# A change to a kernel

A Trainium2 kernel in raw Bass. Each change is traced through the code before it is run; then its result is given, and at the end why.

## The inputs

From the reference program:

~~~python
kernel_name = 'mk_gnn_resnorm_d2_gnn_r32_5546b2'
~~~

The reference program's inputs, by name, type and shape:

~~~text
x: float32 [3125, 128]
src: int32 [53125]
dst: int32 [53125]
edge_type_8: int32 [53125]
L0_gnn_W_w: float32 [8, 128, 128]
L0_gnn_W_al: float32 [8, 128, 128]
L0_gnn_W_ar: float32 [8, 128, 128]
L0_gnn_W_res: float32 [128, 128]
L0_gnn_b_res: float32 [128]
L1_gnn_W1: float32 [128, 128]
L1_gnn_b1: float32 [128]
L1_gnn_g1: float32 [128]
L1_gnn_be1: float32 [128]
L1_gnn_W2: float32 [128, 128]
L1_gnn_b2: float32 [128]
L1_gnn_g2: float32 [128]
L1_gnn_be2: float32 [128]
L1_gnn_W3: float32 [128, 128]
L1_gnn_b3: float32 [128]
~~~

## The kernel

This version passes the check below. Parts that the changes do not touch are left out, as marked.

~~~python
import concourse.bass as bass
from concourse import mybir
from contextlib import ExitStack, contextmanager
import numpy as np
F32 = mybir.dt.float32
F16 = mybir.dt.float16
I32 = mybir.dt.int32
ALU = mybir.AluOpType
ACT = mybir.ActivationFunctionType
AX = mybir.AxisListType
P = 128
N = 3125
F = 128
E = 53125
T = 8
EPS = 1e-5
NB = (N + P - 1) // P
LAST = N - (NB - 1) * P
NPAD = NB * P
KT = (E + P - 1) // P
KG = KT + NB + 1
EB = 4
ER = KT // EB
EW = EB * P
# ... lines 25 to 27 left out
DW = NCH * CH
NOWHERE = 4095
RING = 4
ROUNDS = (NB - 1) // RING
TB = E // N
MARGIN = 5
GW = 16
GB = P // GW
NG = DW // GW
GH = NG // 2
GR = 32
GROWS = 12
GE = GR * GROWS
GT = GE // P
# ... lines 42 to 61 stand in the diff
        k = EB * p + b
        j, i = k // TB, k % TB
        low = i < MARGIN
        base = P * (j - low)
# ... lines 66 to 77 stand in the diff
    def step(self, ins):
        self.n += 1
        ins.then_inc(self.sem, 1)
        self.eng.wait_ge(self.sem, self.at + self.n)
    @contextmanager
    def rounds(self, first, last, per):
        n0 = self.n
        with self.eng.Fori(first, last) as i:
            self.at = (i - first) * per if first else i * per
            yield i
# ... lines 88 to 94 stand in the diff
            return ctx.enter_context(nc.sbuf_tensor(name, shape, dt))
        def sem(name):
            return ctx.enter_context(nc.semaphore(name))
# ... lines 98 to 100 left out
        y_dram = nc.dram_tensor("y_rows", (NPAD, F), F32, kind="Internal").ap()
        x1_dram = nc.dram_tensor("x1_rows", (NPAD, F), F32, kind="Internal").ap()
        packed = nc.dram_tensor("packed_edges", (CROWS, GR), I32, kind="Internal").ap()
        ident = sb("ident", [P, P], F32)
        ident16 = sb("ident16", [P, P], F16)
        ones = sb("ones", [P, P], F32)
        eps = sb("eps", [P, 1], F32)
        iota16 = sb("iota16", [P, KW], F16)
        Wc = sb("Wc", [P, 3, F], F32)
        cols = sb("cols", [P, 7], F32)
        scl = sb("scl", [P, 16], F32)
        row_col = sb("row_col", [P, TB * NB], I32)
        rel_col = sb("rel_col", [P, KT], F32)
        lo_col = sb("lo_col", [P, GT, NG], F16)
        key_col = sb("key_col", [P, GT, NG], F16)
        disC = sb("disC", [P, NB], F32)
        dcc = sb("dcc", [P, NB], F32)
        small = sb("small", [P, 24], F32)
# ... lines 119 to 132 left out
        S = R[:, 0:NPAD]
        disB = R[:, NPAD:2 * NPAD]
        ghl = R[:, 0:TB * 130].bitcast(F16).rearrange("p (t w) -> p t w", w=260)
        at = TB * 130
# ... lines 137 to 140 left out
        A = sb("A", [P, NB, DW], F16)
        Aflat = A[:, :, :].rearrange("p s d -> p (s d)")
        taken = [0]
        def early(n, dt=F32, parts=P):
            a = taken[0]
            taken[0] += n
            assert taken[0] * 2 <= NB * DW
            return Aflat[0:parts, 2 * a:2 * (a + n)].bitcast(dt)
# ... lines 149 to 157 stand in the diff
        e_f = early(4 * EW).rearrange("p (a e) -> p a e", a=4)
        e_tmp = early(EW)
        e_pack = early(EW, I32)
        d_next = early(1)
        n_next = early(2, I32)
        cnt = early(NTHR)
        g_idx = early(2 * GROWS, I32).rearrange("p (h m) -> p h m", h=2)
        g_e = early(2 * GE, I32)
# ... lines 166 to 179 stand in the diff
        onehot_ = early(2 * DW)
        onehot = onehot_.rearrange("p (a d) -> p a d", a=2)
        onehot16 = onehot_.bitcast(F16).rearrange("p (a d) -> p a d", a=4)
# ... lines 183 to 186 left out
        acc = ctx.enter_context(nc.psum_tensor("acc", [P, NCH, 512], F32))
        pst = ctx.enter_context(nc.psum_tensor("pst", [P, 4, P], F32))
        s_const = sem("s_const")
        s_w = sem("s_w")
        s_w1 = sem("s_w1")
        s_e = sem("s_e")
        s_xa = [sem(f"s_xa{h}") for h in range(2)]
        s_ef = sem("s_ef")
        s_et = sem("s_et")
        s_idx = sem("s_idx")
        s_pack = sem("s_pack")
        s_packed = sem("s_packed")
        s_cnt = sem("s_cnt")
        s_off = sem("s_off")
        s_gidx = sem("s_gidx")
        s_gf = sem("s_gf")
        s_gk = sem("s_gk")
        s_gt = sem("s_gt")
        s_gc = sem("s_gc")
        s_viol = sem("s_viol")
        s_vsum = sem("s_vsum")
# ... lines 208 to 221 stand in the diff
        def blk(c):
            return bass.ds(c * P, P)
        def over_blocks(eng, body):
            with eng.Fori(0, ROUNDS) as i:
                for b in range(RING):
                    body(i * RING + b, i, b)
# ... lines 228 to 238 stand in the diff
        g_ga = [sem(f"g_ga{b}") for b in range(2)]
        g_mm = sem("g_mm")
# ... lines 241 to 265 left out
        def agg_pool(pool, q):
            name, k = stages[q]
            rows = table_rows if name == "l0" else y_dram
# ... lines 269 to 276 left out
        def agg_dve(dve, q):
            name, k = stages[q]
            def tiles(i):
                for b in range(2):
                    if name != "deg":
                        if base_g[q] or not isinstance(i, int):
                            dve.wait_ge(g_ga[b], 16 * (base_g[q] // 2) + i * 16)
                        col = row_col if name == "l0" else src_col
# ... lines 285 to 316 left out
        def general_sp(sp):
            for b in range(RING):
                sp.sem_inc(g_st[b], 16)
            def residual(first, l0):
                def body(c, i, b):
                    sp.wait_ge(g_used, first + c + 1)
                    rows = LAST if isinstance(c, int) else P
# ... lines 324 to 329 left out
            def result(stage, dram):
                def body(c, i, b):
                    sp.wait_ge(g_blk, NB * stage + c + 1)
                    rows = LAST if dram is out and isinstance(c, int) else P
                    sp.dma_start(dram[bass.ds(c * P, rows), :], ob[0:rows, b, :]).then_inc(g_st[b], 16)
                return body
            agg_done(sp, 0)
            for first, stage, l0, dram in ((0, 0, True, x1_dram), (NB, 5, False, out)):
                load, put = residual(first, l0), result(stage, dram)
                if stage:
                    for j in range(4):
                        over_blocks(sp, result(j + 1, y_dram))
                    for b in range(RING):
                        sp.wait_ge(g_st[b], 16 * 5 * rounds_of(b) + 16)
                sp.wait_ge(g_used, RING + first)
# ... lines 345 to 347 left out
                over_blocks(sp, both)
            for b in range(RING):
# ... lines 350 to 355 stand in the diff
            nc.gpsimd.iota(iota, pattern=[[1, DW]], base=0, channel_multiplier=0,
                           allow_small_or_imprecise_dtypes=True).then_inc(g_const, 1)
            agg_pool(pool, 1)
            for j in range(4):
                for b in range(RING):
                    pool.wait_ge(g_st[b], 16 * (j + 2) * rounds_of(b) + 16)
                agg_pool(pool, 2 + j)
        def general_act(act):
# ... lines 364 to 367 left out
            def copy_block(stage, func, bias=None, scale=None):
                def body(c, i, b):
                    act.wait_ge(g_tr, NB * stage + c + 1)
                    act.sem_inc(s_pass, 1)
# ... lines 372 to 385 left out
            first = copy_block(1, ACT.Copy)
# ... lines 387 to 419 left out
            first = copy_block(6, ACT.Identity, cols[:, 6:7], 1.0)
# ... lines 421 to 426 left out
        def general_dve(dve):
# ... lines 428 to 433 stand in the diff
            nc.vector.reciprocal(gB, gB).then_inc(g_dis, 1)
            def dis_block(c, i, b):
                dve.wait_ge(g_tr, RING + c + 1)
                nc.vector.tensor_copy(disC[:, bass.ds(c, 1)], pst[:, b % 2, 0:1]).then_inc(g_blk2, 1)
            over_blocks(dve, dis_block)
            agg_dve(dve, 1)
            def norm(c, nv):
                vq.step(nc.vector.bn_stats(bst[:, 0, :], w3t))
                dve.sem_inc(s_pass, 1)
# ... lines 443 to 488 left out
            def fin_block(c, i, b):
                dve.wait_ge(g_tr, RING + NB * 6 + c + 1)
                dve.wait_ge(g_res[b], 32 * rounds_of(b) + 16 * i + 16)
                vq.step(nc.vector.tensor_tensor(w3t, pst[:, b % 2, :], xs[:, b, :], ALU.add))
                dve.sem_inc(g_used, 1)
                norm(c, nvar)
                write_out(c, b, 16 * (5 * rounds_of(b) + i) + 16, NB * 5)
            with vq.rounds(0, ROUNDS, RING * 3) as i:
                for b in range(RING):
# ... lines 498 to 503 stand in the diff
            def dis_block(c, i, b):
                pe.wait_ge(g_hb, c + 1)
                pe.wait_ge(g_blk2, c + 1)
                nc.tensor.transpose(pst[:, b % 2, :], hb[:, b, :], ident[:]).then_inc(g_tr, 1)
# ... lines 508 to 510 left out
            def l0_block(c, i, b):
                pe.wait_ge(g_hb, NB + c + 1)
                nc.tensor.transpose(pst[:, b % 2, :], hb[:, b, :], ident[:]).then_inc(g_tr, 1)
                pe.wait_ge(g_blk, c + 1)
                nc.tensor.transpose(pst[:, 2 + b % 2, :], ob[:, b, :], ident[:]).then_inc(g_tr2, 1)
# ... lines 516 to 525 left out
            def fin_block(c, i, b):
                pe.wait_ge(g_hb, NB * 6 + c + 1)
                pe.wait_ge(g_blk, NB * 5 + c)
                nc.tensor.transpose(pst[:, b % 2, :], hb[:, b, :], ident[:]).then_inc(g_tr, 1)
            over_blocks(pe, fin_block)
        def batch_norm(vq, j):
            vq.step(nc.vector.reciprocal(sd[:, 1:2], sd[:, 0:1]))
# ... lines 533 to 541 stand in the diff
            vq.step(nc.vector.reciprocal(scl[:, at:at + n], scl[:, 8 + at:8 + at + n]))
# ... lines 543 to 612 left out
        def bank(b):
            return b if isinstance(b, int) else bass.ds(b, 1)
        def quick_pool(pool):
            pool.wait_ge(s_idx, 1)
            def gathers(j, first, last):
                for q in range(len(batches(last))):
# ... lines 619 to 621 left out
                    pool.sem_inc(s_pass, 1)
                    a, e = tiles_of(last, q)
                    for i in range(a, e):
                        pool.indirect_dma_start(out=ghl[:, i, 0:2 * F], out_offset=None, in_=table_rows[:, :],
                                                in_offset=bass.IndirectOffsetOnAxis(ap=islot_q[:, i:i + 1], axis=0)
                                                ).then_inc(k_ld[q], 16)
# ... lines 628 to 635 stand in the diff
                sp.dma_start(xs1[0:rows], x[bass.ds(m * P, rows), :]).then_inc(k_ldm, 16)
                sp.dma_start(rs1, res_dram[blk(m), :]).then_inc(k_ldm, 16)
            def store(m):
                sp.wait_ge(k_ob, m + 1)
                sp.dma_start(x1_dram[blk(m), :], ob1).then_inc(k_x1s, 16)
# ... lines 641 to 651 left out
            for g in range(NGR):
# ... lines 653 to 656 left out
                else:
                    sp.dma_start(out[g * 512:N, :], of[0:LAST, g % 2, 0:F]).then_inc(k_out[g % 2], 16)
            for b in range(2):
                sp.wait_ge(k_out[b], 16 * ((NGR + 1 - b) // 2))
# ... lines 661 to 668 stand in the diff
                nc.scalar.activation(w2t, w1t, ACT.Exp).then_inc(k_ex, 1)
            def finish_roots(m):
                act.wait_ge(k_var, m + 1)
                nc.scalar.activation(sd[:, 0:1], mv[:, 0, 1:2], ACT.Sqrt, bias=eps[:], scale=1.0)
                nc.scalar.activation(sd[:, 1:2], small[:, 20:21], ACT.Sqrt).then_inc(k_sq, 1)
            def finish_turn(m):
                act.wait_ge(k_tx, m + 1)
                nc.scalar.copy(hb1, acc[:, 4, 0:F]).then_inc(k_hbx, 1)
            def finish_y(m):
                act.wait_ge(k_y, m + 1)
                act.sem_inc(s_pass, 1)
# ... lines 680 to 709 left out
            for q in range(4):
# ... lines 711 to 713 left out
                def high(g, blocks):
                    act.wait_ge(k_jd, NJ * q + g + 1)
                    act.sem_inc(s_pass, 1)
                    for k, n in enumerate(blocks):
                        v = nc.scalar.activation(Yhl[:, bass.ds(n, 1), 0:F], pst[:, k:k + 1, :], ACT.Copy,
                                                 scale=dcc[:, bass.ds(n, 1)])
                    v.then_inc(k_jh, 1)
# ... lines 721 to 776 left out
        def quick_dve(dve, vq):
# ... lines 778 to 853 left out
            for q in range(4):
# ... lines 855 to 866 left out
                else:
                    if q == 3:
# ... lines 869 to 871 left out
                        vq.step(magnitude(wabs[:], Wc[:, 2, :]))
# ... lines 873 to 879 stand in the diff
                        for k, n in enumerate(blocks):
                            v = stt(Yhl[:, bass.ds(n, 1), F:2 * F].rearrange("p a f -> p (a f)"), pst[:, k, :],
                                    dcc[:, bass.ds(n, 1)], Yhl[:, bass.ds(n, 1), 0:F].rearrange("p a f -> p (a f)"),
                                    ALU.mult, ALU.subtract)
                        v.then_inc(k_jf, 1)
# ... lines 885 to 921 left out
            def rows(g):
# ... lines 923 to 950 left out
        def quick_pe(pe):
# ... lines 952 to 1006 left out
            for q in range(4):
# ... lines 1008 to 1020 left out
                def add(s):
# ... lines 1022 to 1070 left out
                    turn_rows(c - 2)
            for g in range(NCH - 2, NGR):
# ... lines 1073 to 1085 stand in the diff
                at = (1, 0, 2)[j]
                sp.dma_start(e_int[0:ER - 1, at, :], v[0:full].rearrange("(p e) -> p e", e=EW)).then_inc(s_e, 16)
# ... lines 1088 to 1115 stand in the diff
            with sp.Else():
                general_sp(sp)
        @block.gpsimd
        def _(pool):
# ... lines 1120 to 1123 left out
            nc.gpsimd.memset(x_all[:, NB - 1, :], 0.0).then_inc(s_const, 1)
            nc.gpsimd.memset(ident[:], 0.0).then_inc(s_const, 1)
            pool.wait_ge(s_const, 2)
            nc.gpsimd.affine_select(out=ident[:], in_=ident[:], compare_op=ALU.not_equal, fill=1.0, base=0,
                                    pattern=[[-1, P]], channel_multiplier=1).then_inc(s_const, 1)
            nc.gpsimd.memset(ones[:], 1.0)
# ... lines 1130 to 1136 stand in the diff
            nc.gpsimd.memset(src_col[:, KG - 1:KG], 0)
            nc.gpsimd.memset(dst_col[:, KG - 1:KG], float(NOWHERE))
            nc.gpsimd.memset(row_col[:, KT:], 0)
            nc.gpsimd.iota(iota16[:], pattern=[[1, KW]], base=0, channel_multiplier=0,
                           allow_small_or_imprecise_dtypes=True).then_inc(s_const, 1)
            pool.wait_ge(s_gidx, 1)
            pool.wait_ge(s_packed, 32)
            for h in range(2):
                for m in range(GROWS):
                    at = h * GE + m * GR
# ... lines 1147 to 1154 stand in the diff
            with pool.Else():
                general_pool(pool)
        @block.scalar
        def _(act):
            act.dma_start(Ww.rearrange("k (t f) -> k t f", t=T), W_w.rearrange("t k f -> k t f")).then_inc(s_w, 16)
            half = NB // 2
            act.wait_ge(s_const, 1)
            act.dma_start(x_all[:, half:NB - 1, :],
                          x[half * P:(NB - 1) * P, :].rearrange("(c p) f -> p c f", p=P)).then_inc(s_xa[1], 16)
            act.dma_start(x_all[0:LAST, NB - 1, :], x[(NB - 1) * P:N, :]).then_inc(s_xa[1], 16)
# ... lines 1165 to 1201 stand in the diff
            bad = unsorted(act)
            with act.If(bad == 0):
# ... lines 1204 to 1206 left out
        def stt(*a, **k):
            return nc.vector.scalar_tensor_tensor(*a, **k)
        def magnitude(o, i):
            return nc.vector.tensor_scalar(o.bitcast(I32), i.bitcast(I32), 0x7FFFFFFF, None, ALU.bitwise_and)
        @block.vector
        def _(dve):
            vq = Chain(dve, s_vq)
            d, n = e_int[0:ER, 1, :], e_int[0:ER, 0, :]
            ef = e_f[0:ER]
            tmp = e_tmp[0:ER]
            base = cst[0:ER, 8 + NTHR:8 + NTHR + EB]
            top = cst[0:ER, 8 + NTHR + EB:8 + NTHR + 2 * EB]
            def per_tile(v):
                return v.unsqueeze(2).to_broadcast([ER, EB, P])
            def as_tiles(v):
                return v.rearrange("p (b e) -> p b e", b=EB)
            half = NB // 2
# ... lines 1224 to 1282 stand in the diff
            vq.step(nc.vector.tensor_scalar(vall[0:GH, 6:8], small[0:GH, 0:2], float(GE), None, ALU.is_gt))
            vq.step(stt(tmp[:, 0:EW - 1], ef[:, 1, 0:EW - 1], 0.0, ef[:, 1, 1:EW], ALU.add, ALU.is_gt,
                        accum_out=vall[0:ER, 0:1]))
            low(c + 1, 1)
            nc.vector.tensor_tensor(vall[0:ER, 1:2], ef[:, 1, EW - 1:EW], d_next[0:ER], ALU.is_gt)
            nc.vector.tensor_copy(vall[0:ER, 2:3], cnt[0:ER, 0:1])
# ... lines 1289 to 1336 stand in the diff
            with dve.Else():
                general_dve(dve)
# ... lines 1339 to 1357 stand in the diff
                    pe.wait_ge(s_xTs, c)
# ... lines 1359 to 1403 stand in the diff
                                                src_[0:GH, h * GE + e * P:h * GE + (e + 1) * P], ident[0:GH, 0:GH])
# ... lines 1405 to 1414 left out
def kernel(**inputs):
# ... lines 1416 to 1420 left out
    arrays, args = {}, []
    for name in _INS:
        a = _np.ascontiguousarray(inputs[name])
        arrays[f"in_{name}_dram"] = a
        args.append(nc.dram_tensor(f"in_{name}_dram", a.shape, _mybir.dt.from_np(a.dtype), kind="ExternalInput").ap())
# ... lines 1426 to 1431 stand in the diff
    return r.results[0]["out_0_dram"]
~~~

## The check

Each version is built for the chip and then run in the instruction-level simulator with its race detector on. The run must end, and the outputs must be finite and agree with the reference within bounds. A version can fail by a data race, a semaphore race, a deadlock, NaN or inf, wrong values, a read of memory that it has not written, or a refusal by the build. The simulator fills memory that was never written with NaN and refuses most reads of bytes that still belong to an earlier tile. The race detector takes semaphore waits and drains, with what follows from them, as order. Queue order serves between TensorE's matmuls and transposes, except in the row-tile case below; on another engine it does not order a compute instruction's write after an earlier compute instruction's read, whatever the distance. It also counts as data races, when nothing orders them, two engines on one PSUM bank and 32-partition quadrant, reads included; two matmuls from different row tiles of one tiling mode into one bank and quadrant; and two Pool instructions in which different Q7 cores both read or both write the same 16 partitions, the cores being counted from each operand's start partition. A wait on an engine's compute instruction covers its earlier compute instructions. Most reads of SBUF or PSUM bytes last written under another tensor's name are refused, padding included.

## Change 1, to the kernel above

~~~diff
--- before.py
+++ after.py
@@ -42,20 +42,25 @@
 KW = NB * GW
 CROWS = (KT * P + GE) // GR
 NTHR = 9
+GCODE = 1 << 16
+KCODE = 1 << 7
+PAD_EDGE = (NOWHERE // GW) * GCODE
+TR = 3
+TROUNDS = (NB - 1) // TR
 BATCH = [(0, 5), (5, 9), (9, 13), (13, 17)]
 OHS = 6
 AHS = 4
 S1 = 17
 S2 = 21
 def constants():
-    c = np.zeros((P, 8 + NTHR + 3 * EB + (NTHR + 1) * (NG + 1)), np.float32)
+    c = np.zeros((P, 8 + NTHR + 2 * EB), np.float32)
     p = np.arange(ER)
     gb = (p * EW * N) // (E * GW) - 3
     c[:ER, 0] = EW
     c[ER - 1, 0] = ETAIL
     c[:LAST, 3] = 1
     for h in range(2):
-        c[:GH, 1 + h] = GW * (GH * h + np.arange(GH))
+        c[:GH, 1 + h] = GCODE * (GH * h + np.arange(GH))
     for m in range(NTHR):
         c[:ER, 8 + m] = GW * (gb + m)
     for b in range(EB):
@@ -66,12 +71,15 @@
         width = np.where(low | (i >= TB - MARGIN), 2 * P, P)
         c[:ER, 8 + NTHR + b] = base
         c[:ER, 8 + NTHR + EB + b] = np.where(j == NB - 1, NOWHERE, base + width - 1)
-    at = 8 + NTHR + 3 * EB
+    return c
+def window_masks():
+    gb = (np.arange(ER) * EW * N) // (E * GW) - 3
     g = np.arange(NG + 1)
-    for m in range(NTHR):
-        c[:ER, at + m * (NG + 1):at + (m + 1) * (NG + 1)] = g[None] == (gb + m)[:, None]
-    c[:ER, at + NTHR * (NG + 1):] = g[None] >= (gb + NTHR)[:, None]
-    return c
+    m = np.zeros((ER, NTHR + 1, NG + 1), np.float16)
+    for k in range(NTHR):
+        m[:, k] = g[None] == (gb + k)[:, None]
+    m[:, NTHR] = g[None] >= (gb + NTHR)[:, None]
+    return m.reshape(ER, -1)
 class Chain:
     def __init__(self, eng, sem):
         self.eng, self.sem, self.n, self.at = eng, sem, 0, 0
@@ -88,7 +96,7 @@
         assert self.n - n0 == per, (self.n - n0, per)
         self.n = n0 + (last - first) * per
         self.at = 0
-def build(nc, x, src, dst, etype, W_w, W_res, b_res, W1, b1, g1, be1, W2, b2, g2, be2, W3, b3, const, out):
+def build(nc, x, src, dst, etype, W_w, W_res, b_res, W1, b1, g1, be1, W2, b2, g2, be2, W3, b3, const, masks, out):
     ctx = ExitStack()
     with ctx:
         def sb(name, shape, dt):
@@ -149,9 +157,11 @@
         Ww = early(T * F)
         Wres = early(F)
         bres = early(F)
-        Wmax = early(F)
-        wtmp = early(F)
-        cst = early(8 + NTHR + 3 * EB + (NTHR + 1) * (NG + 1))
+        bounds = early(1 + F)
+        wtmp = early(3 * F)
+        cst = early(8 + NTHR + 2 * EB)
+        mask16 = early((NTHR + 1) * (NG + 1) // 2)[0:ER].bitcast(F16)
+        cnt16 = early((NTHR + 1) // 2)[0:ER].bitcast(F16)
         x_all = early(NB * F).rearrange("p (c f) -> p c f", f=F)
         g_m = early(GROWS, I32)
         e_int = early(3 * EW, I32).rearrange("p (a e) -> p a e", a=3)
@@ -166,14 +176,15 @@
         g_t = early(2 * GE, I32)
         g_a = early(2 * GE)
         g_b = early(2 * GE)
-        g_c = early(2 * GE)
+        t_src = early(EW, I32)
+        t_dst = early(EW, I32)
         off_i = early(6, I32)
         src_col = early(KG, I32)
         dst_col = early(KG)
         xs = early(RING * F).rearrange("p (a f) -> p a f", f=F)
         hb = early(RING * F).rearrange("p (a f) -> p a f", f=F)
-        trow = early(RING * T * F).bitcast(F16).rearrange("p (a t f) -> p a t f", a=RING, t=T)
-        rrow = early(RING * F).rearrange("p (a f) -> p a f", a=RING)
+        trow = early(TR * T * F).bitcast(F16).rearrange("p (a t f) -> p a t f", a=TR, t=T)
+        rrow = early(TR * F).rearrange("p (a f) -> p a f", a=TR)
         rs = early(RING * F).rearrange("p (a f) -> p a f", f=F)
         ob = early(RING * F).rearrange("p (a f) -> p a f", f=F)
         iota = early(DW)
@@ -208,14 +219,14 @@
         s_flag = sem("s_flag")
         s_bnd = sem("s_bnd")
         s_bnp = sem("s_bnp")
-        s_xin = [sem(f"s_xin{b}") for b in range(RING)]
+        s_xin = [sem(f"s_xin{b}") for b in range(TR)]
         s_scl = sem("s_scl")
         s_xt = sem("s_xt")
         s_xTs = sem("s_xTs")
         s_mm1 = sem("s_mm1")
         s_thi = sem("s_thi")
         s_tlo = sem("s_tlo")
-        s_tw = [sem(f"s_tw{b}") for b in range(RING)]
+        s_tw = [sem(f"s_tw{b}") for b in range(TR)]
         s_vq = sem("s_vq")
         s_pass = sem("s_pass")
         block = ctx.enter_context(nc.Block())
@@ -228,11 +239,15 @@
             body(NB - 1, ROUNDS, 0)
         def rounds_of(b):
             return ROUNDS + (b == 0)
+        def table_stored(b):
+            return 32 * (TROUNDS + (b == 0)) + 32
         def chunk(c):
             return bass.ds(c * CH, CH)
         def unsorted(eng):
             eng.wait_ge(s_flag, 1)
             return eng.value_load(flag[0:1, 0:1], min_val=0, max_val=1)
+        g_et = sem("g_et")
+        g_col = sem("g_col")
         g_const = sem("g_const")
         g_isl = sem("g_isl")
         g_oh = sem("g_oh")
@@ -350,6 +365,7 @@
                 sp.wait_ge(g_st[b], 16 * 6 * rounds_of(b) + 16)
         def general_pool(pool):
             pool.wait_ge(s_idx, 1)
+            pool.wait_ge(g_col, 1)
             nc.gpsimd.memset(zero, 0.0)
             nc.gpsimd.memset(gB, 1.0)
             nc.gpsimd.memset(gS, 0.0)
@@ -428,6 +444,11 @@
             vq = Chain(dve, g_vq)
             dve.sem_inc(g_used, RING)
             dve.sem_inc(g_blk2, 1)
+            dve.wait_ge(g_et, 1)
+            for j, col in enumerate((src_col, dst_col)):
+                v = nc.vector.tensor_copy(col[:, 0:KT].rearrange("q (p b) -> q b p", b=EB),
+                                          acc[:, j, 0:KT].rearrange("q (b p) -> q b p", b=EB))
+            v.then_inc(g_col, 1)
             dve.wait_ge(g_const, 1)
             agg_dve(dve, 0)
             dve.wait_ge(g_drain, NCH)
@@ -498,6 +519,12 @@
                     fin_block(i * RING + b, i, b)
             fin_block(NB - 1, ROUNDS, 0)
         def general_pe(pe):
+            for j in range(2):
+                for b in range(EB):
+                    m = nc.tensor.transpose(acc[:, j, b * ER:(b + 1) * ER], e_f[0:ER, j, b * P:(b + 1) * P],
+                                            ident[0:ER, 0:ER])
+            m.then_inc(g_et, 1)
+            pe.wait_ge(g_col, 1)
             pe.wait_ge(g_const, 1)
             agg_pe(pe, 0)
             pe.sem_inc(g_tr, RING)
@@ -533,9 +560,11 @@
             vq.step(nc.vector.tensor_tensor(gs[:, 0:1], sd[:, 1:2], cols[:, 3 * j + 1:3 * j + 2], ALU.mult))
             vq.step(nc.vector.tensor_tensor(sd[:, 1:2], mv[:, 0, 0:1], gs[:, 0:1], ALU.mult))
             return nc.vector.tensor_tensor(gs[:, 1:2], cols[:, 3 * j + 2:3 * j + 3], sd[:, 1:2], ALU.subtract)
-        def nc_scale(vq, rows, at, n):
+        def power_scale(vq, rows, at, n, times=None):
             b = small[:, 12:12 + n]
             vq.step(nc.vector.reduce_max(b, rows, axis=AX.X))
+            if times is not None:
+                vq.step(nc.vector.tensor_scalar(b, b, times, None, ALU.mult))
             vq.step(nc.vector.tensor_scalar(b, b, 1e-30, None, ALU.max))
             vq.step(nc.vector.tensor_scalar(b.bitcast(I32), b.bitcast(I32), 0x7F800000, None, ALU.bitwise_and))
             vq.step(nc.vector.tensor_scalar(scl[:, 8 + at:8 + at + n], b, 2.0 ** -14, None, ALU.mult))
@@ -628,8 +657,8 @@
             over_rounds(pool, gathers)
         def quick_sp(sp):
             sp.sem_inc(k_x1s, 16)
-            for b in range(RING):
-                sp.wait_ge(s_tw[b], 32 * rounds_of(b) + 32)
+            for b in range(TR):
+                sp.wait_ge(s_tw[b], table_stored(b))
             def load(m):
                 sp.wait_ge(k_used, m + 1)
                 rows = LAST if isinstance(m, int) and m == NB - 1 else P
@@ -661,8 +690,8 @@
         def quick_act(act):
             for a, e in BATCH:
                 nc.scalar.copy(islot_q[:, a:e], row_col[:, a:e]).then_inc(k_ix, 1)
-            for b in range(RING):
-                act.wait_ge(s_tw[b], 32 * rounds_of(b) + 32)
+            for b in range(TR):
+                act.wait_ge(s_tw[b], table_stored(b))
             act.wait_ge(k_start, 1)
             def finish_exp(m):
                 act.wait_ge(k_z, m + 1)
@@ -873,7 +902,7 @@
                         nc.vector.tensor_scalar(wabs[:], wabs[:], small[:, 16:17], 1.01, ALU.mult,
                                                 ALU.mult).then_inc(k_mx, 1)
                         dve.wait_ge(k_mx, 2)
-                        nc_scale(vq, pst[:, 3:4, :], 4, 1)
+                        power_scale(vq, pst[:, 3:4, :], 4, 1)
                     nc.vector.tensor_scalar(dcc[:], disC[:], scl[:, q + 1:q + 2], None, ALU.mult).then_inc(k_dcc, 1)
                     def low(g, blocks):
                         dve.wait_ge(k_jh, NJ * (q - 1) + g + 1)
@@ -1073,13 +1102,16 @@
                 turn_rows(g)
         @block.sync
         def _(sp):
-            for b in range(RING):
+            for b in range(TR):
                 sp.sem_inc(s_tw[b], 32)
             half = NB // 2
             def load_x(c, count, b):
                 rows = LAST if isinstance(c, int) and c == NB - 1 else P
                 sp.dma_start(xs[0:rows, b, :], x[bass.ds(c * P, rows), :]).then_inc(s_xin[b], 16)
+            load_x(0, 0, 0)
             sp.dma_start(x_all[:, 0:half, :], x[0:half * P, :].rearrange("(c p) f -> p c f", p=P)).then_inc(s_xa[0], 16)
+            for b in range(1, TR):
+                load_x(b, 0, b)
             sp.wait_ge(s_const, 1)
             full = (ER - 1) * EW
             for j, v in enumerate((dst, src, etype)):
@@ -1088,28 +1120,30 @@
                 sp.dma_start(e_int[ER - 1:ER, at, 0:ETAIL], v[full:E].rearrange("(a e) -> a e", a=1)).then_inc(s_e, 16)
             sp.dma_start(n_next[0:ER - 2, :], dst[EW:full].rearrange("(p e) -> p e", e=EW)[:, 0:2]).then_inc(s_e, 16)
             sp.dma_start(n_next[ER - 2:ER - 1, :], dst[full:full + 2].rearrange("(p e) -> p e", e=2)).then_inc(s_e, 16)
-            for b in range(RING):
-                load_x(b, 0, b)
-            sp.wait_ge(s_pack, 1)
-            rows = KT * P // GR
-            sp.dma_start(packed[0:rows, :].rearrange("(p r) e -> p (r e)", r=EW // GR), e_pack[0:ER, :]).then_inc(s_packed, 16)
-            sp.dma_start(packed[rows:CROWS, :], g_t[0:CROWS - rows, 0:GR]).then_inc(s_packed, 16)
             def store(c, i, b):
                 sp.wait_ge(s_thi, c + 1)
                 sp.dma_start(res_dram[blk(c), :], rrow[:, b, :]).then_inc(s_tw[b], 16)
                 sp.wait_ge(s_tlo, c + 1)
                 sp.dma_start(table[blk(c), :], trow[:, b, :, :].rearrange("p t f -> p (t f)")).then_inc(s_tw[b], 16)
-            with sp.Fori(0, ROUNDS - 1) as i:
-                for b in range(RING):
-                    sp.wait_ge(s_xTs, i * RING + b + 1)
-                    load_x((i + 1) * RING + b, i + 1, b)
-                    store(i * RING + b, i, b)
-            for b in range(RING):
+            def in_and_out(first, last):
+                with sp.Fori(first, last) as i:
+                    for b in range(TR):
+                        sp.wait_ge(s_xTs, i * TR + b + 1)
+                        load_x((i + 1) * TR + b, i + 1, b)
+                        store(i * TR + b, i, b)
+            in_and_out(0, 2)
+            sp.wait_ge(s_const, 4)
+            sp.wait_ge(s_pack, 1)
+            rows = KT * P // GR
+            sp.dma_start(packed[0:rows, :].rearrange("(p r) e -> p (r e)", r=EW // GR), e_pack[0:ER, :]).then_inc(s_packed, 16)
+            sp.dma_start(packed[rows:CROWS, :], g_t[0:CROWS - rows, 0:GR]).then_inc(s_packed, 16)
+            in_and_out(2, TROUNDS - 1)
+            for b in range(TR):
                 if b == 0:
-                    sp.wait_ge(s_xTs, NB - RING)
-                    load_x(NB - 1, ROUNDS, 0)
-                store((ROUNDS - 1) * RING + b, ROUNDS - 1, b)
-            store(NB - 1, ROUNDS, 0)
+                    sp.wait_ge(s_xTs, NB - TR)
+                    load_x(NB - 1, TROUNDS, 0)
+                store((TROUNDS - 1) * TR + b, TROUNDS - 1, b)
+            store(NB - 1, TROUNDS, 0)
             bad = unsorted(sp)
             with sp.If(bad == 0):
                 quick_sp(sp)
@@ -1130,7 +1164,7 @@
             nc.gpsimd.memset(eps[:], EPS)
             nc.gpsimd.memset(vall[:], 0.0)
             nc.gpsimd.iota(g_m, pattern=[[1, GROWS]], base=0, channel_multiplier=0)
-            nc.gpsimd.memset(g_t[:], NOWHERE * 4096)
+            nc.gpsimd.memset(g_t[:], PAD_EDGE)
             nc.gpsimd.iota(src_col[:, KT:KT + NB], pattern=[[P, NB]], base=0, channel_multiplier=1)
             nc.gpsimd.iota(dst_col[:, KT:KT + NB], pattern=[[P, NB]], base=0, channel_multiplier=1,
                            allow_small_or_imprecise_dtypes=True)
@@ -1147,8 +1181,8 @@
                     pool.indirect_dma_start(out=g_e[0:GH, at:at + GR], out_offset=None, in_=packed[:, :],
                                             in_offset=bass.IndirectOffsetOnAxis(ap=g_idx[0:GH, h, m:m + 1], axis=0)
                                             ).then_inc(s_gf, 16)
-            for b in range(RING):
-                pool.wait_ge(s_tw[b], 32 * rounds_of(b) + 32)
+            for b in range(TR):
+                pool.wait_ge(s_tw[b], table_stored(b))
             bad = unsorted(pool)
             with pool.If(bad == 0):
                 quick_pool(pool)
@@ -1165,37 +1199,43 @@
             act.dma_start(Wres, W_res).then_inc(s_w, 16)
             act.dma_start(bres[0:1, :], b_res.rearrange("(a f) -> a f", a=1)).then_inc(s_w, 16)
             act.dma_start(cst, const).then_inc(s_w, 16)
+            act.dma_start(mask16, masks).then_inc(s_w, 16)
             for j, w in enumerate((W1, W2, W3)):
                 act.dma_start(Wc[:, j, :], w).then_inc(s_w1, 16)
             for j, v in enumerate((b1, g1, be1, b2, g2, be2, b3)):
                 act.dma_start(cols[:, j:j + 1], v.rearrange("(f a) -> f a", a=1)).then_inc(s_w1, 16)
-            act.wait_ge(s_et, 1)
-            for j, col in enumerate((src_col, dst_col, row_col, rel_col)):
-                v = nc.scalar.copy(col[:, 0:KT].rearrange("q (p b) -> q b p", b=EB),
-                                   acc[:, j, 0:KT].rearrange("q (b p) -> q b p", b=EB))
-            v.then_inc(s_idx, 1)
             def turned(c, b):
                 act.wait_ge(s_xt, c + 1)
                 nc.scalar.copy(hb[:, b, :], pst[:, b, :]).then_inc(s_xTs, 1)
             def high(c, i, b):
                 act.wait_ge(s_mm1, c + 1)
                 act.wait_ge(s_tw[b], 32 * i + 32)
-                k = 3 * (b % 2)
-                nc.scalar.copy(rrow[:, b, :], acc[:, k + 2, 0:F])
+                nc.scalar.copy(rrow[:, b, :], acc[:, 6, 0:F])
                 nc.scalar.activation(trow[:, b, :, 0:F],
-                                     acc[:, k:k + 2, :].rearrange("p a (u f) -> p (a u) f", f=F), ACT.Copy,
+                                     acc[:, 2 * b:2 * b + 2, :].rearrange("p a (u f) -> p (a u) f", f=F), ACT.Copy,
                                      scale=scl[:, 0:1]).then_inc(s_thi, 1)
             turned(0, 0)
+            turned(1, 1)
             act.wait_ge(s_scl, 1)
-            with act.Fori(0, ROUNDS) as i:
-                for b in range(RING):
-                    c = i * RING + b
-                    turned(c + 1, (b + 1) % RING)
+            high(0, 0, 0)
+            turned(2, 2)
+            high(1, 0, 1)
+            turned(3, 0)
+            high(2, 0, 2)
+            with act.Fori(1, TROUNDS) as i:
+                for b in range(TR):
+                    c = i * TR + b
+                    turned(c + 1, (b + 1) % TR)
                     high(c, i, b)
-            high(NB - 1, ROUNDS, 0)
+            high(NB - 1, TROUNDS, 0)
+            act.wait_ge(s_et, 1)
+            for j, col in enumerate((row_col, rel_col)):
+                v = nc.scalar.copy(col[:, 0:KT].rearrange("q (p b) -> q b p", b=EB),
+                                   acc[:, 2 + j, 0:KT].rearrange("q (b p) -> q b p", b=EB))
+            v.then_inc(s_idx, 1)
             act.wait_ge(s_gt, 1)
             for h in range(2):
-                for col, bank in ((key_col, h), (lo_col, 2 + h)):
+                for col, bank in ((key_col, 4 + h), (lo_col, h)):
                     v = nc.scalar.copy(col[:, :, h * GH:(h + 1) * GH],
                                        acc[:, bank, 0:GT * GH].rearrange("p (e g) -> p e g", e=GT))
             v.then_inc(s_gc, 1)
@@ -1224,59 +1264,68 @@
             dve.wait_ge(s_xa[0], 16)
             nc.vector.tensor_reduce(small[:, 3:4], x_all[:, 0:half, :].rearrange("p c f -> p (c f)"), AX.X, ALU.max,
                                     apply_absolute_value=True)
-            dve.wait_ge(s_const, 4)
-            dve.wait_ge(s_e, 16 * 8)
-            stt(e_pack[0:ER], d, 4096.0, n, ALU.mult, ALU.add).then_inc(s_pack, 1)
-            nc.vector.tensor_copy(ef[:, 0, :], n)
-            vq.step(nc.vector.tensor_copy(ef[:, 1, :], d))
-            dve.wait_ge(s_w, 16 * 4)
-            stt(ef[:, 2, :], n, float(T), e_int[0:ER, 2, :], ALU.mult, ALU.add)
-            nc.vector.tensor_tensor(as_tiles(ef[:, 3, :]), as_tiles(ef[:, 1, :]), per_tile(base),
-                                    ALU.subtract).then_inc(s_ef, 1)
             dve.wait_ge(s_xa[1], 32)
             vq.step(nc.vector.tensor_reduce(small[:, 4:5], x_all[:, half:NB, :].rearrange("p c f -> p (c f)"), AX.X,
                                             ALU.max, apply_absolute_value=True))
-            nc.vector.tensor_tensor(small[:, 3:4], small[:, 3:4], small[:, 4:5], ALU.max).then_inc(s_bnd, 1)
-            nc.vector.tensor_reduce(Wmax, Ww.rearrange("k (t f) -> k f t", t=T), AX.X, ALU.max,
-                                    apply_absolute_value=True)
+            nc.vector.tensor_tensor(bounds[:, 0:1], small[:, 3:4], small[:, 4:5], ALU.max)
+            dve.wait_ge(s_w, 16 * 5)
+            nc.vector.tensor_reduce(bounds[:, 1:1 + F], Ww.rearrange("k (t f) -> k f t", t=T), AX.X, ALU.max,
+                                    apply_absolute_value=True).then_inc(s_bnd, 1)
+            dve.wait_ge(s_const, 4)
+            dve.wait_ge(s_e, 16 * 8)
+            nc.vector.tensor_copy(ef[:, 0, :], n)
+            vq.step(nc.vector.tensor_copy(ef[:, 1, :], d))
+            dve.wait_ge(s_bnp, 1)
+            vq.step(nc.vector.tensor_copy(small[:, 5:6], acc[:, 5, 0:1]))
+            power_scale(vq, acc[:, 5:6, 1:1 + F], 0, 1, small[:, 5:6])
+            dve.sem_inc(s_scl, 1)
             def threshold(m):
                 return nc.vector.tensor_scalar(tmp, ef[:, 1, :], cst[0:ER, 8 + m:9 + m], None, ALU.is_lt, ALU.add,
                                                accum_out=cnt[0:ER, m:m + 1])
-            vq.step(threshold(0))
-            dve.wait_ge(s_bnp, 1)
-            vq.step(nc.vector.reduce_max(small[0:1, 4:5], acc[0:1, 6, 8:8 + P], axis=AX.X))
-            dve.sem_inc(s_bnd, 1)
-            vq.step(threshold(1))
-            dve.wait_ge(s_bnp, 2)
-            vq.step(nc.vector.tensor_copy(small[:, 5:6], acc[:, 6, 4:5]))
-            nc.vector.tensor_scalar(wtmp, Wmax, small[:, 5:6], None, ALU.mult).then_inc(s_bnd, 1)
-            vq.step(threshold(2))
-            dve.wait_ge(s_bnp, 3)
-            nc_scale(vq, acc[:, 6:7, 0:F], 0, 1)
-            dve.sem_inc(s_scl, 1)
             def low(c, b):
                 dve.wait_ge(s_thi, c + 1)
-                k = 3 * (b % 2)
-                stt(trow[:, b, :, F:2 * F], acc[:, k:k + 2, :].rearrange("p a (u f) -> p (a u) f", f=F),
+                stt(trow[:, b, :, F:2 * F], acc[:, 2 * b:2 * b + 2, :].rearrange("p a (u f) -> p (a u) f", f=F),
                     scl[:, 0:1], trow[:, b, :, 0:F], ALU.mult, ALU.subtract).then_inc(s_tlo, 1)
-            for m in range(3, NTHR - 1):
-                vq.step(threshold(m))
-            threshold(NTHR - 1).then_inc(s_cnt, 1)
-            for b in range(RING):
-                low(b, b)
+            vq.step(threshold(0))
+            low(0, 0)
+            vq.step(threshold(1))
+            vq.step(threshold(2))
+            low(1, 1)
+            vq.step(threshold(3))
+            vq.step(threshold(4))
+            low(2, 2)
+            vq.step(threshold(5))
+            vq.step(threshold(6))
+            low(3, 0)
+            vq.step(threshold(7))
+            vq.step(threshold(8))
+            nc.vector.tensor_copy(cnt16[:, 0:NTHR], cnt[0:ER])
+            nc.vector.tensor_copy(cnt16[:, NTHR:NTHR + 1], cst[0:ER, 0:1]).then_inc(s_cnt, 1)
+            low(4, 1)
+            nc.vector.tensor_scalar(t_src[0:ER], n, 7, None, ALU.logical_shift_right)
+            vq.step(nc.vector.tensor_scalar(t_dst[0:ER], d, 4, None, ALU.logical_shift_right))
+            low(5, 2)
+            vq.step(stt(e_pack[0:ER], t_src[0:ER], float(GW * KCODE - P), n, ALU.mult, ALU.add))
+            vq.step(stt(e_pack[0:ER], d, float(KCODE), e_pack[0:ER], ALU.mult, ALU.add))
+            low(6, 0)
+            stt(e_pack[0:ER], t_dst[0:ER], float(GCODE - GW * KCODE), e_pack[0:ER], ALU.mult,
+                ALU.add).then_inc(s_pack, 1)
+            low(7, 1)
             dve.wait_ge(s_off, 1)
-            dve.wait_ge(s_cnt, 1)
-            vq.step(nc.vector.tensor_copy(off_i[0:GH, 0:4], acc[0:GH, 6, 0:4]))
+            vq.step(nc.vector.tensor_copy(off_i[0:GH, 0:4], acc[0:GH, 5, 0:4]))
             vq.step(nc.vector.tensor_scalar(off_i[0:GH, 0:2], off_i[0:GH, 0:2], 5, None, ALU.logical_shift_right))
             for h in range(2):
                 v = nc.vector.tensor_tensor(g_idx[0:GH, h, :], g_m[0:GH, :],
                                             off_i[0:GH, h:h + 1].to_broadcast([GH, GROWS]), ALU.add)
             v.then_inc(s_gidx, 1)
+            low(8, 2)
+            nc.vector.tensor_tensor(as_tiles(ef[:, 3, :]), as_tiles(ef[:, 1, :]), per_tile(base), ALU.subtract)
+            stt(ef[:, 2, :], n, float(T), e_int[0:ER, 2, :], ALU.mult, ALU.add).then_inc(s_ef, 1)
             stt(small[0:GH, 0:2], off_i[0:GH, 0:2], -float(GR), off_i[0:GH, 2:4], ALU.mult, ALU.add)
-            with dve.Fori(1, ROUNDS - 2) as i:
-                for b in range(RING):
-                    low(i * RING + b, b)
-            c = (ROUNDS - 2) * RING
+            with dve.Fori(3, TROUNDS - 2) as i:
+                for b in range(TR):
+                    low(i * TR + b, b)
+            c = (TROUNDS - 2) * TR
             low(c, 0)
             nc.vector.tensor_copy(valid[:], cst[:, 3:4])
             vq.step(nc.vector.tensor_copy(d_next[0:ER], n_next[0:ER, 0:1]))
@@ -1289,48 +1338,41 @@
             nc.vector.tensor_tensor(vall[0:ER, 3:4], cst[0:ER, 0:1], cnt[0:ER, NTHR - 1:NTHR], ALU.subtract)
             vq.step(stt(as_tiles(tmp), as_tiles(ef[:, 1, :]), 0.0, per_tile(base), ALU.add, ALU.is_lt,
                         accum_out=vall[0:ER, 4:5]))
+            low(c + 2, 2)
             vq.step(stt(as_tiles(tmp), as_tiles(ef[:, 1, :]), 0.0, per_tile(top), ALU.add, ALU.is_gt,
                         accum_out=vall[0:ER, 5:6]))
-            low(c + 2, 2)
             nc.vector.reduce_sum(small[:, 2:3], vall[:], axis=AX.X).then_inc(s_viol, 1)
+            c += TR
+            low(c, 0)
             dve.wait_ge(s_w1, 16 * 10)
-            magnitude(e_f[:, 0, F:4 * F], Wc[:, :, :].rearrange("p j f -> p (j f)"))
+            magnitude(wtmp[:], Wc[:, :, :].rearrange("p j f -> p (j f)"))
             for j in range(2):
                 magnitude(small[:, 6 + j:7 + j], cols[:, 3 * j + 1:3 * j + 2])
                 v = magnitude(small[:, 8 + j:9 + j], cols[:, 3 * j + 2:3 * j + 3])
             vq.step(v)
             vq.step(stt(small[:, 10:12], small[:, 6:8], 1.01 * N ** 0.5, small[:, 8:10], ALU.mult, ALU.add))
-            nc.vector.tensor_scalar(e_f[:, 0, F:2 * F], e_f[:, 0, F:2 * F], 1.01 * F ** 0.5, None, ALU.mult)
+            nc.vector.tensor_scalar(wtmp[:, 0:F], wtmp[:, 0:F], 1.01 * F ** 0.5, None, ALU.mult)
             for j in range(2):
-                w = e_f[:, 0, (2 + j) * F:(3 + j) * F]
+                w = wtmp[:, (1 + j) * F:(2 + j) * F]
                 v = nc.vector.tensor_scalar(w, w, small[:, 10 + j:11 + j], None, ALU.mult)
             v.then_inc(s_bnd, 1)
-            low(c + 3, 3)
-            e, t, a, b, cc = g_e[0:GH], g_t[0:GH], g_a[0:GH], g_b[0:GH], g_c[0:GH]
-            c += RING
-            low(c, 0)
+            low(c + 1, 1)
+            e, t = g_e[0:GH], g_t[0:GH]
             dve.wait_ge(s_gf, 16 * 2 * GROWS)
-            vq.step(nc.vector.tensor_scalar(t, e, 12, None, ALU.logical_shift_right))
+            nc.vector.tensor_scalar(t, e, P - 1, None, ALU.bitwise_and)
             for h in range(2):
-                v = nc.vector.tensor_scalar(a[:, h * GE:(h + 1) * GE], t[:, h * GE:(h + 1) * GE],
-                                            cst[0:GH, 1 + h:2 + h], None, ALU.subtract)
+                half_ = slice(h * GE, (h + 1) * GE)
+                v = nc.vector.tensor_scalar(e[:, half_], e[:, half_], cst[0:GH, 1 + h:2 + h], None, ALU.subtract)
             vq.step(v)
-            low(c + 1, 1)
-            vq.step(nc.vector.tensor_scalar(b, a, float(GW), None, ALU.is_ge))
-            nc.vector.tensor_scalar(cc, a, 0.0, float(GW - 1), ALU.max, ALU.min)
-            vq.step(nc.vector.tensor_scalar(t, e, 4095, 7, ALU.bitwise_and, ALU.logical_shift_right))
             low(c + 2, 2)
-            vq.step(stt(b, a, 0.0, b, ALU.is_lt, ALU.add))
-            vq.step(stt(cc, b, 1024.0, cc, ALU.mult, ALU.add))
-            low(c + 3, 3)
-            vq.step(stt(a, t, float(GW), cc, ALU.mult, ALU.add))
-            vq.step(nc.vector.tensor_scalar(t, e, P - 1, None, ALU.bitwise_and))
-            nc.vector.tensor_copy(b, t).then_inc(s_gk, 1)
+            vq.step(nc.vector.tensor_scalar(e, e, 7, None, ALU.arith_shift_right))
+            nc.vector.tensor_copy(g_a[0:GH], e)
+            nc.vector.tensor_copy(g_b[0:GH], t).then_inc(s_gk, 1)
             low(NB - 1, 0)
             dve.wait_ge(s_vsum, 1)
             nc.vector.tensor_scalar(flag[:], acc[:, 6, 4:5], 1.0, None, ALU.min).then_inc(s_flag, 1)
-            dve.wait_ge(s_bnp, 4)
-            nc_scale(vq, pst[:, 0:3, :], 1, 3)
+            dve.wait_ge(s_bnp, 2)
+            power_scale(vq, pst[:, 0:3, :], 1, 3)
             bad = unsorted(dve)
             with dve.If(bad == 0):
                 quick_dve(dve, vq)
@@ -1339,19 +1381,6 @@
         @block.tensor
         def _(pe):
             pe.wait_ge(s_const, 4)
-            pe.wait_ge(s_ef, 1)
-            for j in range(4):
-                for b in range(EB):
-                    m = nc.tensor.transpose(acc[:, j, b * ER:(b + 1) * ER], e_f[0:ER, j, b * P:(b + 1) * P],
-                                            ident[0:ER, 0:ER])
-            m.then_inc(s_et, 1)
-            pe.wait_ge(s_bnd, 1)
-            nc.tensor.transpose(acc[0:1, 6, 8:8 + P], small[:, 3:4], ident[:]).then_inc(s_bnp, 1)
-            pe.wait_ge(s_bnd, 2)
-            nc.tensor.matmul(acc[:, 6, 4:5], ones[0:1, :], small[0:1, 4:5], start=True, stop=True).then_inc(s_bnp, 1)
-            pe.wait_ge(s_bnd, 3)
-            nc.tensor.matmul(acc[:, 6, 0:F], ones[:], wtmp, start=True, stop=True).then_inc(s_bnp, 1)
-            pe.wait_ge(s_w, 16 * 4)
             def turn(c, count, b):
                 pe.wait_ge(s_xin[b], 16 * count + 16)
                 if not isinstance(c, int) or c:
@@ -1359,45 +1388,67 @@
                 nc.tensor.transpose(pst[:, b, :], xs[:, b, :], ident[:]).then_inc(s_xt, 1)
             def products(c, b):
                 pe.wait_ge(s_xTs, c + 1)
-                if not isinstance(c, int) or c >= 2:
-                    pe.wait_ge(s_tlo, c - 1)
-                k = 3 * (b % 2)
+                if not isinstance(c, int) or c >= 3:
+                    pe.wait_ge(s_tlo, c - 2)
                 for h in range(2):
-                    nc.tensor.matmul(acc[:, k + h, 0:512], hb[:, b, :], Ww[:, h * 512:(h + 1) * 512], start=True,
+                    nc.tensor.matmul(acc[:, 2 * b + h, 0:512], hb[:, b, :], Ww[:, h * 512:(h + 1) * 512], start=True,
                                      stop=True)
-                nc.tensor.matmul(acc[:, k + 2, 0:F], hb[:, b, :], Wres, start=True, stop=False)
-                nc.tensor.matmul(acc[:, k + 2, 0:F], ones[0:1, :], bres[0:1, :], start=False,
-                                 stop=True).then_inc(s_mm1, 1)
-            def table_round(i):
-                for b in range(RING):
-                    turn(i * RING + b + 1, i + (b + 1) // RING, (b + 1) % RING)
-                    products(i * RING + b, b)
-            pe.wait_ge(s_idx, 1)
+                if not isinstance(c, int) or c >= 1:
+                    pe.wait_ge(s_thi, c)
+                nc.tensor.matmul(acc[:, 6, 0:F], hb[:, b, :], Wres, start=True, stop=False)
+                nc.tensor.matmul(acc[:, 6, 0:F], ones[0:1, :], bres[0:1, :], start=False, stop=True).then_inc(s_mm1, 1)
+            def turn_next(i, b):
+                turn(i * TR + b + 1, i + (b + 1) // TR, (b + 1) % TR)
+            pe.wait_ge(s_w, 16 * 5)
             turn(0, 0, 0)
-            table_round(0)
+            turn_next(0, 0)
+            products(0, 0)
+            pe.wait_ge(s_bnd, 1)
+            nc.tensor.matmul(acc[:, 5, 0:1 + F], ones[:], bounds[:], start=True, stop=True).then_inc(s_bnp, 1)
+            turn_next(0, 1)
+            products(1, 1)
+            pe.wait_ge(s_scl, 1)
+            turn_next(0, 2)
+            products(2, 2)
+            for b in range(TR):
+                turn_next(1, b)
+                products(TR + b, b)
+            for b in range(2):
+                turn_next(2, b)
+                products(2 * TR + b, b)
+            pe.wait_ge(s_tlo, 2 * TR)
             pe.wait_ge(s_cnt, 1)
-            pe.wait_ge(s_scl, 1)
-            at = 8 + NTHR + 3 * EB
             for j in range(4):
                 h, nxt = j % 2, j // 2
                 for m in range(NTHR + 1):
-                    a = at + m * (NG + 1) + h * GH + nxt
-                    rhs = cnt[0:ER, m:m + 1] if m < NTHR else cst[0:ER, 0:1]
-                    v = nc.tensor.matmul(acc[0:GH, 6, j:j + 1], cst[0:ER, a:a + GH], rhs, start=(m == 0),
+                    a = m * (NG + 1) + h * GH + nxt
+                    v = nc.tensor.matmul(acc[0:GH, 5, j:j + 1], mask16[:, a:a + GH], cnt16[:, m:m + 1], start=(m == 0),
                                          stop=(m == NTHR))
             v.then_inc(s_off, 1)
-            with pe.Fori(1, ROUNDS) as i:
-                table_round(i)
+            turn_next(2, 2)
+            pe.wait_ge(s_gidx, 1)
+            products(3 * TR - 1, 2)
+            with pe.Fori(3, TROUNDS) as i:
+                for b in range(TR):
+                    turn_next(i, b)
+                    products(i * TR + b, b)
             products(NB - 1, 0)
-            pe.wait_ge(s_xTs, NB)
-            pe.wait_ge(s_bnd, 4)
-            nc.tensor.matmul(pst[:, 0:3, :].rearrange("p q f -> p (q f)"), ones[:], e_f[:, 0, F:4 * F], start=True,
+            pe.wait_ge(s_ef, 1)
+            pe.wait_ge(s_tlo, NB - 2)
+            for j in range(2):
+                for b in range(EB):
+                    v = nc.tensor.transpose(acc[:, 2 + j, b * ER:(b + 1) * ER], e_f[0:ER, 2 + j, b * P:(b + 1) * P],
+                                            ident[0:ER, 0:ER])
+            v.then_inc(s_et, 1)
+            pe.wait_ge(s_viol, 1)
+            pe.wait_ge(s_thi, NB)
+            nc.tensor.matmul(acc[:, 6, 4:5], ones[:], small[:, 2:3], start=True, stop=True).then_inc(s_vsum, 1)
+            pe.wait_ge(s_bnd, 2)
+            nc.tensor.matmul(pst[:, 0:3, :].rearrange("p q f -> p (q f)"), ones[:], wtmp[:], start=True,
                              stop=True).then_inc(s_bnp, 1)
-            pe.wait_ge(s_viol, 1)
-            nc.tensor.matmul(acc[:, 6, 4:5], ones[:], small[:, 2:3], start=True, stop=True).then_inc(s_vsum, 1)
             pe.wait_ge(s_gk, 1)
             pe.wait_ge(s_tlo, NB)
-            for src_, bank in ((g_a, 0), (g_b, 2)):
+            for src_, bank in ((g_a, 4), (g_b, 0)):
                 for h in range(2):
                     for e in range(GT):
                         v = nc.tensor.transpose(acc[:, bank + h, e * GH:(e + 1) * GH],
@@ -1426,6 +1477,9 @@
     c = constants()
     arrays["const_dram"] = c
     args.append(nc.dram_tensor("const_dram", c.shape, _mybir.dt.float32, kind="ExternalInput").ap())
+    m = window_masks()
+    arrays["masks_dram"] = m
+    args.append(nc.dram_tensor("masks_dram", m.shape, _mybir.dt.float16, kind="ExternalInput").ap())
     args.append(nc.dram_tensor("out_0_dram", (N, F), _mybir.dt.float32, kind="ExternalOutput").ap())
     build(nc, *args)
     r = _run(nc, [arrays], core_ids=[0])
~~~

### Trace

1. The hunks in order.
- Constants: GCODE = 65536, KCODE = 128, PAD_EDGE = 255·65536, TR = 3, TROUNDS = 8. `cst` shrinks to 25 columns, and the masks become a float16 input.
- Allocations: `bounds` (129 words), `mask16`, `cnt16`, `t_src` and `t_dst` appear, and `wtmp` grows to 384. `g_c` goes. `trow` and `rrow` drop to 3 slots.
- Semaphores: `s_xin` and `s_tw` become 3 wide; `g_et` and `g_col` are new.
- General path: it now transposes and copies `src_col` and `dst_col` itself.
- `power_scale` gains `times`.
- SP: loads and stores go in rounds of 3, with the packed stores after two rounds.
- Pool: pad value and table waits.
- ACT: `high` reads banks 2b, 2b+1 and 6. The index copies move to the end, and the key banks become 4+h and h.
- DVE: bounds come first, thresholds interleave with `low`, and there is a new edge code and a new key computation.
- PE: bounds in bank 5, offsets in bank 5, the table pipeline three deep, and late transposes.

2. Do the table rounds cover 25 blocks? NB = 25, so 8·3 = 24 blocks and block 24 takes b = 0. SP's `in_and_out(0, 2)` loads 3..8 and stores 0..5. `in_and_out(2, 7)` loads 9..23 and stores 6..20. The tail loads 24 and stores 21..24. `table_stored(0)` = 32·9+32 = 320, which is the initial 32 plus nine pairs of 16. For b = 1 it is 288. The counts agree.

3. Can the new order deadlock? PE runs turn 0, turn 1, products 0, then waits `s_bnd` 1 and issues the bounds matmul. DVE reaches `s_bnd` with only x and weights loaded. ACT does `turned(0)` and `turned(1)` before waiting `s_scl`, so turn 2 (`s_xTs` ≥ 2) proceeds. Products 1 waits `s_thi` ≥ 1, which needs `s_scl`, which needs `s_bnp` 1, already issued.

In the middle, PE does turn 8 and products 7, then waits `s_tlo` ≥ 6 and `s_cnt`. Turn 9 needs load 9, which SP issues only after `s_pack`. DVE raises `s_pack` after `low(6, 0)`, which needs `high(6)`: products 6 is done, and `s_tw[0]` ≥ 96 is met by stores 0 and 3. `s_gidx` needs `low(7, 1)` and `s_off`, both ahead of turn 9. The cycle does not close. At the end PE waits `s_ef` and `s_tlo` ≥ 23; `low(22, 1)` stands before DVE's `s_gf` wait. Every wait has its producer ahead.

4. Are PSUM banks shared by two engines at once? Block c uses banks 2b and 2b+1. Products c waits `s_tlo` ≥ c−2, that is `low(c-3)`, the last reader of that pair. Bank 6 is rewritten only after `s_thi` ≥ c, when `high(c-1)` has finished its earlier copy too.

Bank 5 first holds the bounds. DVE's reads end inside `vq.step` before `dve.sem_inc(s_scl, 1)`, and PE waits `s_scl` before products 2. It then holds the offsets: `s_tlo` ≥ 6 means `low(5, 2)` is done, and `s_gidx` precedes products 8. The late transposes into banks 2 and 3 wait `s_tlo` ≥ 23, that is block 22. Banks 4, 5, 0 and 1 wait `s_tlo` ≥ 25. `pst` is written for `wtmp` after `s_thi` ≥ 25, past ACT's `turned(24)`. PSUM is ordered.

5. Are the SBUF slots reused safely? `hb[b]` for block c+1 is written after ACT has done `high(c-1)`, whose `s_mm1` wait covers products c−2. `xs[b]` is reloaded after `s_xTs` ≥ c+1. `trow` and `rrow` wait on `s_tw[b]`. These hold.

6. Is x_all's padding ordered, now that DVE reads it before `s_const` 4? ACT waits `s_const` 1 before its x_all DMAs, and DVE waits `s_xa[1]` 32. The order follows transitively from Pool's memset.

7. Is the looser bound harmful? Column 0 of bank 5 is a sum of per-partition maxima, so it is at least the maximum and the scale only shrinks. A float16 high and low pair keeps enough bits, since the loss is at most about seven binades. It costs no visible accuracy.

8. Is the offset matmul legal? `mask16` and `cnt16` are both float16, K = 104. Counts are at most 512, exact in float16. The four groups in bank 5 run one after another in separate columns. `s_w` now has five DMAs, and the waits read 16·5.

9. Is the edge code exact? `t_src`·1920 + n gives (n & 127) + (n >> 7)·2048. Adding 128·d and t_dst·63488 gives (d >> 4)·65536 + (d & 15)·128 besides. For d = 3124 it stays near 12.8 million, and the pad 16,711,680 is below 2^24. The Trainium skill's VectorE page says integers go through fp32, exact only below 2^24, so the sums hold. After subtracting the group and shifting by 7, the key is 0..399 for the own group and at least 512 or negative otherwise. Sorted windows and pads stay far below float16's 65504.

10. Does each step of the new key code on DVE have its wait? The lines are:
`nc.vector.tensor_scalar(t, e, P - 1, None, ALU.bitwise_and)`
then, for h = 0 and 1,
`v = nc.vector.tensor_scalar(e[:, half_], e[:, half_], cst[0:GH, 1 + h:2 + h], None, ALU.subtract)`
and only then `vq.step(v)`.

The first instruction reads all of `g_e[0:GH]`, 768 words per partition. The h = 0 instruction writes words 0..383 of the same bytes, and h = 1 writes 384..767. No semaphore increment hangs on the first, and no wait or drain stands between. Only queue order on VectorE separates the earlier read from the write, and the check says that does not order a write after an earlier read.

Could another wait cover it? `dve.wait_ge(s_gf, 16 * 2 * GROWS)` stands before the read, and `vq.step(v)` comes after the writes. Nothing falls between. The removed code wrote its result into `a` and left `e` alone, so the in-place form is what creates the pair.

11. Is this reached on every run? The lines stand in the vector block before `unsorted(dve)`, outside any branch, so both paths execute them. Remaining key lines: the shift in place follows `vq.step(v)`, and the copies to `g_a` and `g_b` follow another step. The earlier pack steps follow a step wherever they depend on one another, and the `tmp` rewrites are each stepped.

12. Other new reads: `g_t` is overwritten after `s_gf`, which follows `s_packed`, so SP's read of the pad rows is ordered. The general path's columns come after `g_et` and `g_col`; `e_f` planes 0 and 1 are no longer overwritten by the weight bounds.

13. Weighing: deadlock, banks, values and space close. The unordered in-place subtraction over `g_e` right behind the mask read is met on every schedule. The forecast is a data race on `g_e` between two VectorE instructions.

Verdict before the run: it fails with a data race (chance of passing: 6 in 100).

### Result

The version failed with a data race.

~~~text
RaceCondition: Single-core race (core 0)
WRITE(A) without proper synchronization with prior op READ(A) which is DVE instruction #79, but this WRITE is only synchronized with DVE instructions through #74.
Prior Instruction I-2665 : DVE TensorScalarPtr wait:S[s_gf]>=384 out=[dt.int32@A_set+11432:[[39200, 98], [1, 768]]] in=[dt.int32@A_set+10664:[[39200, 98], [1, 768]], 127] op0=AluOpType.bitwise_and reverse0=False op1=AluOpType.bypass reverse1=False apply_transpose=False is_tensor_scalar_addr=False is_scalar_tensor_tensor=False is_tensor_tensor_scan=False negate_second_output=False 
Current Instruction I-2666 : DVE TensorScalarPtr out=[dt.int32@A_set+10664:[[39200, 98], [1, 384]]] in=[dt.int32@A_set+10664:[[39200, 98], [1, 384]], dt.float32@A_set+1794:[[39200, 98], [1, 1]]] op0=AluOpType.subtract reverse0=False op1=AluOpType.bypass reverse1=False apply_transpose=False is_tensor_scalar_addr=False is_scalar_tensor_tensor=False is_tensor_tensor_scan=False negate_second_output=False 
~~~

## Trying a fix

Step 10 found this fault. I-2665 is the mask read of 768 words at `A_set+10664`; I-2666 is the h = 0 subtraction over its first 384. The write is ordered only through DVE #74, the read being #79. Stepping the read is needed. ACT also lost its order behind the index copies, formerly had through PE's `s_idx` wait.

~~~diff
--- before.py
+++ after.py
@@ -1240,4 +1240,5 @@
                                        acc[:, bank, 0:GT * GH].rearrange("p (e g) -> p e g", e=GT))
             v.then_inc(s_gc, 1)
+            act.wait_ge(s_idx, 1)
             bad = unsorted(act)
             with act.If(bad == 0):
@@ -1360,5 +1361,5 @@
             e, t = g_e[0:GH], g_t[0:GH]
             dve.wait_ge(s_gf, 16 * 2 * GROWS)
-            nc.vector.tensor_scalar(t, e, P - 1, None, ALU.bitwise_and)
+            vq.step(nc.vector.tensor_scalar(t, e, P - 1, None, ALU.bitwise_and))
             for h in range(2):
                 half_ = slice(h * GE, (h + 1) * GE)
@@ -1374,4 +1375,5 @@
             dve.wait_ge(s_bnp, 2)
             power_scale(vq, pst[:, 0:3, :], 1, 3)
+            dve.wait_ge(s_idx, 1)
             bad = unsorted(dve)
             with dve.If(bad == 0):
~~~

The stepped mask completes before either half of `g_e` is overwritten, and the chain counts the extra step itself. The two `s_idx` waits order `row_col` and `rel_col` for their readers; their producer needs only `s_et` and the finished table blocks, so no cycle arises. The remaining risk is in left-out quick-path lines, where the moved key banks or late copies may meet another unordered access that the first race hid. Chance of passing: 77 in 100.

The patched version passed the check.

The pass confirms that stepping the mask read cures the race: the in-place subtraction now waits for it. The patched version was not run on a chip. No run tested the `s_idx` waits alone. The ACT wait orders the printed `row_col` read in `quick_act`; the DVE wait rests on a guess at left-out `rel_col` readers and may be extra order.

## Why change 1 failed

The rule is the check's own: outside TensorE, queue order does not order a compute instruction's write after an earlier compute instruction's read. Before the change no line of the key computation wrote `g_e`, so no write there followed a read of it.

A second rule bears on the index copies: a later read on ACT of what ACT wrote needs a wait as well.

Harm on a chip is not settled. The Trainium skill's VectorE page measures stale data for an unwaited read after a write, and says an instruction that is not held starts before the pipe has emptied; a write after a read is a different case.

The trace in hindsight. Step 10 decided it, with the right pair, direction and words; step 11 rightly put it on every run. Step 12 is loose in one detail: the removed weight-bound lines wrote only plane 0, `e_f[:, 0, F:4 * F]`, so plane 1 was never overwritten by them. The result settles the doubt in step 10 about another wait covering the read: none does.

One change was listed in step 1 ("The index copies move to the end") but its reader was never followed. ACT now writes `row_col` late, and `quick_act` read it with no ACT wait on `s_idx` in the printed lines; `s_flag` does not depend on those copies. Formerly PE's `pe.wait_ge(s_idx, 1)` before the first turn gave ACT that order through `s_xt`. The patched version restores it with `act.wait_ge(s_idx, 1)`. This is likely a second race; no run showed it on its own.

To carry over. When a change turns a result of an engine other than TensorE from a separate buffer into an in-place write, look for an earlier unwaited reader of that buffer on the same queue. When writes move later on an engine, recheck which wait its own later reads relied on.
